# A change to a kernel

A Trainium2 kernel in raw Bass. Each change is traced through the code before it is run; then its result is given, and at the end why.

## The reference

~~~python
import numpy as np
import jax
import jax.numpy as jnp
def _softmax(x, axis=-1):
    return jax.nn.softmax(x, axis=axis)
def _gelu(x):
    return jax.nn.gelu(x, approximate=True)
def _silu(x):
    return jax.nn.silu(x)
def _sigmoid(x):
    return jax.nn.sigmoid(x)
def _layernorm(x, axis=-1, eps=1e-05):
    m = jnp.mean(x, axis=axis, keepdims=True)
    v = jnp.var(x, axis=axis, keepdims=True)
    return (x - m) / jnp.sqrt(v + eps)
def _scatter_add(tgt, idx, src, axis=0):
    return tgt.at[idx].add(src)
def _segment_sum(src, seg, n):
    return jax.ops.segment_sum(src, seg, n)
kernel_name = 'mk_seq_postln_d1_jaxref_r4_2034ee'
def setup_inputs(seed: int=0):
    np.random.seed(seed)
    _w = jnp.asarray
    def _L0_attn_setup():
        import jax, jax.numpy as jnp
        import numpy as np
        import math
        N_HEAD = 16
        N_EMBD = 256
        HEAD_D = N_EMBD // N_HEAD
        BASE = 2500
        def rope(Y):
            d = Y.shape[-1]
            t = Y.shape[-2]
            theta = BASE ** (-2.0 * jnp.arange(d // 2, dtype=Y.dtype) / d)
            theta2 = jnp.concatenate([theta, theta], axis=0)
            pos = jnp.arange(1, t + 1, dtype=Y.dtype)
            C = pos[:, None] * theta2[None, :]
            cos, sin = (jnp.cos(C), jnp.sin(C))
            Y2 = jnp.concatenate([-Y[..., d // 2:], Y[..., :d // 2]], axis=-1)
            return Y * cos + Y2 * sin
        key = jax.random.key(seed)
        ks = jax.random.split(key, 9)
        s = 0.02
        x = jax.random.normal(ks[0], (4, 512, N_EMBD), dtype=jnp.float32)
        Wq = jax.random.normal(ks[1], (N_EMBD, N_EMBD), dtype=jnp.float32) * s
        bq = jnp.zeros((N_EMBD,), dtype=jnp.float32)
        Wk = jax.random.normal(ks[2], (N_EMBD, N_EMBD), dtype=jnp.float32) * s
        bk = jnp.zeros((N_EMBD,), dtype=jnp.float32)
        Wv = jax.random.normal(ks[3], (N_EMBD, N_EMBD), dtype=jnp.float32) * s
        bv = jnp.zeros((N_EMBD,), dtype=jnp.float32)
        Wo = jax.random.normal(ks[4], (N_EMBD, N_EMBD), dtype=jnp.float32) * s
        bo = jnp.zeros((N_EMBD,), dtype=jnp.float32)
        return {'x': x, 'Wq': Wq, 'bq': bq, 'Wk': Wk, 'bk': bk, 'Wv': Wv, 'bv': bv, 'Wo': Wo, 'bo': bo}
    _L0_attn_in = _L0_attn_setup()
    def _L0_ffn_setup():
        import jax, jax.numpy as jnp
        import numpy as np
        D_IN, D_HID = (256, 1024)
        def _ternary(key, shape):
            return jax.random.randint(key, shape, -1, 2).astype(jnp.float32)
        def _tlin(x, w, s):
            return jnp.einsum('bsi,oi->bso', x, w) * s
        key = jax.random.key(seed)
        ks = jax.random.split(key, 12)
        inv = lambda fan: 1.0 / np.sqrt(fan).astype(np.float32)
        return {'x': jax.random.normal(ks[0], (4, 512, D_IN), dtype=jnp.float32), 'w1_w': _ternary(ks[1], (D_HID, D_IN)), 'w1_s': jax.random.uniform(ks[2], (D_HID,), dtype=jnp.float32) * inv(D_IN), 'w2_w': _ternary(ks[3], (D_HID, D_IN)), 'w2_s': jax.random.uniform(ks[4], (D_HID,), dtype=jnp.float32) * inv(D_IN), 'h1_w': _ternary(ks[5], (D_HID, D_HID)), 'h1_s': jax.random.uniform(ks[6], (D_HID,), dtype=jnp.float32) * inv(D_HID), 'h2_w': _ternary(ks[7], (D_HID, D_HID)), 'h2_s': jax.random.uniform(ks[8], (D_HID,), dtype=jnp.float32) * inv(D_HID), 'w3_w': _ternary(ks[9], (D_IN, D_HID)), 'w3_s': jax.random.uniform(ks[10], (D_IN,), dtype=jnp.float32) * inv(D_HID)}
    _L0_ffn_in = _L0_ffn_setup()
    _d = {'L0_attn_x': _L0_attn_in['x'], 'L0_attn_Wq': _L0_attn_in['Wq'], 'L0_attn_bq': _L0_attn_in['bq'], 'L0_attn_Wk': _L0_attn_in['Wk'], 'L0_attn_bk': _L0_attn_in['bk'], 'L0_attn_Wv': _L0_attn_in['Wv'], 'L0_attn_bv': _L0_attn_in['bv'], 'L0_attn_Wo': _L0_attn_in['Wo'], 'L0_attn_bo': _L0_attn_in['bo'], 'L0_ffn_w1_w': _L0_ffn_in['w1_w'], 'L0_ffn_w1_s': _L0_ffn_in['w1_s'], 'L0_ffn_w2_w': _L0_ffn_in['w2_w'], 'L0_ffn_w2_s': _L0_ffn_in['w2_s'], 'L0_ffn_h1_w': _L0_ffn_in['h1_w'], 'L0_ffn_h1_s': _L0_ffn_in['h1_s'], 'L0_ffn_h2_w': _L0_ffn_in['h2_w'], 'L0_ffn_h2_s': _L0_ffn_in['h2_s'], 'L0_ffn_w3_w': _L0_ffn_in['w3_w'], 'L0_ffn_w3_s': _L0_ffn_in['w3_s']}
    _x0 = _d['L0_attn_x']
    _d['L0_attn_x'] = jax.random.normal(jax.random.fold_in(jax.random.key(seed), 1), (1, 4096, 256), dtype=_x0.dtype)
    del _x0
    return _d
def reference(L0_attn_x, L0_attn_Wq, L0_attn_bq, L0_attn_Wk, L0_attn_bk, L0_attn_Wv, L0_attn_bv, L0_attn_Wo, L0_attn_bo, L0_ffn_w1_w, L0_ffn_w1_s, L0_ffn_w2_w, L0_ffn_w2_s, L0_ffn_h1_w, L0_ffn_h1_s, L0_ffn_h2_w, L0_ffn_h2_s, L0_ffn_w3_w, L0_ffn_w3_s):
    def _L0_attn_ref(x, Wq, bq, Wk, bk, Wv, bv, Wo, bo):
        import jax, jax.numpy as jnp
        import numpy as np
        import math
        N_HEAD = 16
        N_EMBD = 256
        HEAD_D = N_EMBD // N_HEAD
        BASE = 2500
        def rope(Y):
            d = Y.shape[-1]
            t = Y.shape[-2]
            theta = BASE ** (-2.0 * jnp.arange(d // 2, dtype=Y.dtype) / d)
            theta2 = jnp.concatenate([theta, theta], axis=0)
            pos = jnp.arange(1, t + 1, dtype=Y.dtype)
            C = pos[:, None] * theta2[None, :]
            cos, sin = (jnp.cos(C), jnp.sin(C))
            Y2 = jnp.concatenate([-Y[..., d // 2:], Y[..., :d // 2]], axis=-1)
            return Y * cos + Y2 * sin
        b, t, _ = x.shape
        def split_heads(y):
            return y.reshape(b, t, N_HEAD, HEAD_D).transpose(0, 2, 1, 3)
        q = split_heads(x @ Wq.T + bq)
        k = split_heads(x @ Wk.T + bk)
        v = split_heads(x @ Wv.T + bv)
        q, k = (rope(q), rope(k))
        scale = math.sqrt(HEAD_D)
        att = jnp.einsum('bhqd,bhkd->bhqk', q, k) / scale
        mask = jnp.tril(jnp.ones((t, t), dtype=bool))
        att = jnp.where(mask, att, -jnp.inf)
        att = jax.nn.softmax(att, axis=-1)
        y = jnp.einsum('bhqk,bhkd->bhqd', att, v)
        y = y.transpose(0, 2, 1, 3).reshape(b, t, N_EMBD)
        return y @ Wo.T + bo
    def _L0_ffn_ref(x, w1_w, w1_s, w2_w, w2_s, h1_w, h1_s, h2_w, h2_s, w3_w, w3_s):
        import jax, jax.numpy as jnp
        import numpy as np
        D_IN, D_HID = (256, 1024)
        def _ternary(key, shape):
            return jax.random.randint(key, shape, -1, 2).astype(jnp.float32)
        def _tlin(x, w, s):
            return jnp.einsum('bsi,oi->bso', x, w) * s
        h = jax.nn.silu(_tlin(x, w1_w, w1_s)) * _tlin(x, w2_w, w2_s)
        h = jax.nn.gelu(_tlin(h, h1_w, h1_s), approximate=False)
        h = jax.nn.gelu(_tlin(h, h2_w, h2_s), approximate=False)
        return _tlin(h, w3_w, w3_s)
    x = L0_attn_x
    x = _layernorm(x + _L0_attn_ref(x, L0_attn_Wq, L0_attn_bq, L0_attn_Wk, L0_attn_bk, L0_attn_Wv, L0_attn_bv, L0_attn_Wo, L0_attn_bo), axis=-1)
    x = _layernorm(x + _L0_ffn_ref(x, L0_ffn_w1_w, L0_ffn_w1_s, L0_ffn_w2_w, L0_ffn_w2_s, L0_ffn_h1_w, L0_ffn_h1_s, L0_ffn_h2_w, L0_ffn_h2_s, L0_ffn_w3_w, L0_ffn_w3_s), axis=-1)
    return x
_drawn_inputs = setup_inputs
def setup_inputs(seed=0):
    import zlib
    import numpy as np
    out = dict(_drawn_inputs(seed))
    spreads = {'L0_attn_bq': (0.0, 0.8),
     'L0_attn_bk': (0.0, 0.8),
     'L0_attn_bv': (0.0, 0.1),
     'L0_attn_bo': (0.0, 0.1)}
    factors = {'L0_attn_Wq': 8.0,
     'L0_attn_Wk': 8.0,
     'L0_attn_Wv': 8.0,
     'L0_ffn_w1_w': 8.0,
     'L0_ffn_w1_s': 8.0,
     'L0_ffn_w2_w': 8.0,
     'L0_ffn_w2_s': 8.0,
     'L0_ffn_h1_w': 8.0,
     'L0_ffn_h1_s': 8.0,
     'L0_ffn_h2_w': 8.0,
     'L0_ffn_h2_s': 8.0,
     'L0_ffn_w3_w': 8.0,
     'L0_ffn_w3_s': 8.0}
    for name, (base, spread) in spreads.items():
        noise = np.random.default_rng([zlib.crc32(name.encode()), seed]).standard_normal(out[name].shape)
        drawn = base * np.exp(spread * noise) if base else spread * noise
        out[name] = jnp.asarray(drawn.astype(out[name].dtype))
    for name, factor in factors.items():
        out[name] = (out[name] * factor).astype(out[name].dtype)
    return out
~~~

## The kernel

This version passes the check below. Parts that the changes do not touch are left out, as marked.

~~~python
import concourse.bass as bass
from concourse import mybir
from contextlib import ExitStack
import numpy as np
F32 = mybir.dt.float32
F32R = mybir.dt.float32r
BF16 = mybir.dt.bfloat16
ACT = mybir.ActivationFunctionType
ALU = mybir.AluOpType
AX = mybir.AxisListType
P = 128
T = 4096
D = 256
DH = D // P
HEADS = 16
HD = D // HEADS
CH = 512
NCH = T // CH
TPC = CH // P
NT = T // P
QUAD = 4
NQUAD = HEADS // QUAD
# ... lines 23 to 26 left out
PARTS = 3
TERMS = [(0, 0), (0, 1), (1, 0), (1, 1), (0, 2), (2, 0)]
SROWS = HD * len(TERMS)
TURN = -1
# ... lines 31 to 33 left out
RING_R = 4
RING_K = 3
RING_P = 4
MASKED = -1e30
EPS = 1e-5
def project(nc, io, qp_d, kp_d, v_d):
    with ExitStack() as ctx:
        def sb(name, shape, dt=F32):
            return ctx.enter_context(nc.sbuf_tensor("pr_" + name, shape, dt))
        def sem(name):
            return ctx.enter_context(nc.semaphore("pr_" + name))
# ... lines 45 to 63 left out
        v_ps = [ctx.enter_context(nc.psum_tensor(f"pr_v{i}", [P, 2, D], F32)) for i in range(2)]
# ... lines 65 to 80 left out
        def _(act):
            for dst, src in ((wq, "WqT"), (wk, "WkT"), (wv, "WvT")):
                act.dma_start(dst[:, :, :], io[src].rearrange("(c p) o -> p c o", p=P)).then_inc(weights_loaded, 16)
            act.dma_start(bias[:, :], io["bias"]).then_inc(weights_loaded, 16)
            act.dma_start(sign[:, :], io["sign"]).then_inc(weights_loaded, 16)
            act.dma_start(bv[:, :], io["bv"].partition_broadcast(P)).then_inc(weights_loaded, 16)
            def load(u, n):
                act.dma_start(xt[:, u, :, :], io["xT"][n]).then_inc(x_loaded[u], 16)
                act.dma_start(cos[:, u, :], io["cos"][n]).then_inc(tables_loaded[u], 16)
                act.dma_start(sin[:, u, :], io["sin"][n]).then_inc(tables_loaded[u], 16)
# ... lines 91 to 98 left out
        def _(pool):
            nc.gpsimd.memset(vals[:, :, :, :, :], 1.0).then_inc(v_ones, 1)
        @block.tensor
        def _(pe):
            pe.wait_ge(weights_ready, 6)
            with pe.Fori(0, NCH // 2) as it:
                for u in range(2):
                    pe.wait_ge(x_loaded[u], it * 16 + 16)
                    for i, (w, wr) in enumerate(((wq, wqr), (wk, wkr))):
                        for half in range(DH):
                            cols = slice(half * P, (half + 1) * P)
                            pe.wait_ge(pair_taken, it * 2 * PAIRS + PAIRS * u + DH * i + half + 1)
                            for bank, weight in ((main_ps[half], w), (rot_ps[half], wr)):
                                for c in range(DH):
                                    last = nc.tensor.matmul(bank[:, :], weight[:, c, cols], xt[:, u, c, :],
                                                            start=(c == 0), stop=(c == DH - 1))
                            last.then_inc(pair_ready, 1)
                        pe.wait_ge(v_taken, it * 4 + 2 * u + i + 1)
                        for j in range(2):
                            tile = slice((2 * i + j) * P, (2 * i + j + 1) * P)
                            for c in range(DH):
                                last = nc.tensor.matmul(v_ps[i][:, j, :], xt[:, u, c, tile], wv[:, c, :],
                                                        start=(c == 0), stop=(c == DH - 1))
                        last.then_inc(v_ready, 1)
        @block.vector
        def _(dve):
# ... lines 125 to 141 left out
            with dve.Fori(0, NCH // 2) as it:
                for u in range(2):
                    dve.wait_ge(tables_loaded[u], it * 32 + 32)
                    for i in range(2):
                        for half in range(DH):
# ... lines 147 to 153 left out
                            nc.vector.scalar_tensor_tensor(out=t2[:, :], in0=rot_ps[s][:, :],
                                                           scalar=bias[:, b0 + DH:b0 + DH + 1], in1=sin[:, u, :],
                                                           op0=ALU.add, op1=ALU.mult).then_inc(pair_taken, 1)
                            dve.wait_ge(pair_taken, it * 2 * PAIRS + m + 1 + 2)
                            nc.vector.tensor_tensor(full[:, :], t1[:, :], t2[:, :], ALU.add).then_inc(step, 1)
# ... lines 159 to 171 left out
                        for j in range(2):
                            last = nc.vector.tensor_tensor(
                                vals[:, i, j, :, 0:HD], v_ps[i][:, j, :].rearrange("p (h d) -> p h d", d=HD),
                                bv[:, :].rearrange("p (h d) -> p h d", d=HD), ALU.add)
                        last.then_inc(v_taken, 1)
        @block.sync
        def _(sp):
# ... lines 179 to 198 left out
def attend_plan():
    blocks = []
    for quad in range(NQUAD):
        blocks += [(quad, c) for c in (range(NCH) if quad % 2 == 0 else reversed(range(NCH)))]
    units = [(n, i, h, s) for n, (_, c) in enumerate(blocks) for i in range(TPC) for h in range(QUAD) for s in range(c + 1)]
    groups = [(n, j) for n, (_, c) in enumerate(blocks) for j in range(TPC * (c + 1))]
    last_unit = {x[0]: k for k, x in enumerate(units)}
    turn_after = {min(k + TURN_LAG, len(units) - 1): n for n, k in last_unit.items()}
    rows = []
    for k, x in enumerate(units):
        rows.append(x)
        if k in turn_after:
            rows.append((turn_after[k], TURN, 0, 0))
    return blocks, rows, groups
def row_width(c, i, s):
    return CH if s < c else (i + 1) * P
def key_start(c, j):
    return max(0, j * P - c * CH)
def rows_before_keys(blocks, rows, groups):
    turn_at = {n: r for r, (n, i, _, _) in enumerate(rows) if i == TURN}
    size = [QUAD * TPC * (c * CH + (TPC + 1) * P // 2) for _, c in blocks]
    total = sum(size)
    before, r, row_cols, key_cols, start = [], 0, 0, 0, 0
    for n, j in groups:
        c = blocks[n][1]
        for h in range(QUAD):
            if (j, h) == (0, 0):
                start = key_cols
            rise = size[n + 1] if n + 1 < NQUAD * NCH else 0
            goal = min(total, start + size[n] + SLACK + (key_cols - start) * rise // size[n])
            while r < len(rows) and (row_cols < goal or rows[r][1] == TURN):
                m, i, _, s = rows[r]
                row_cols += 0 if i == TURN else row_width(blocks[m][1], i, s)
# ... lines 232 to 234 left out
            key_cols += CH - key_start(c, j)
    assert r == len(rows)
    return before
def attend(nc, io, qp_d, kp_d, v_d, max_d, o_d, front, prep):
    blocks, rows, groups = attend_plan()
    before = rows_before_keys(blocks, rows, groups)
    NB = len(blocks)
    NG = len(groups)
    last_row = {n: r for r, (n, i, _, _) in enumerate(rows) if i != TURN}
# ... lines 244 to 249 stand in the diff
    rows_done = min(g for g in range(NG) if before[QUAD * g + QUAD - 1] == len(rows))
    with ExitStack() as ctx:
        def sb(name, shape, dt=F32):
            return ctx.enter_context(nc.sbuf_tensor("at_" + name, shape, dt))
        def sem(name):
            return ctx.enter_context(nc.semaphore("at_" + name))
        qst = [front.qst, sb("q_stack1", [P, NCH, QUAD, CH], BF16)]
        kst = [front.kst, sb("k_stack1", [P, QUAD, T], BF16)]
        vq = [front.vq, sb("values1", [P, NT * QUAD * VW + 32 - VW])]
        probs = sb("probs", [P, RING_P, QUAD, CH])
        outs = sb("outs", [P, 2, CH])
        ident32, mask32 = front.ident32, front.mask32
        ident = sb("ident", [P, P], BF16)
        mask = sb("mask", [P, P], BF16)
        segmax = sb("segmax", [P, 2, QUAD * TPC, NCH])
        negmax = sb("negmax", [P, QUAD * TPC])
        maxrest = sb("maxrest", [P, QUAD * TPC])
        maxparts = sb("maxparts", [P, 2, PARTS, QUAD * TPC], BF16)
        maxrows = sb("maxrows", [MR, 2, P], BF16)
        row_ps = [ctx.enter_context(nc.psum_tensor(f"at_row{i}", [P, CH], F32)) for i in range(RING_R)]
        key_ps = [ctx.enter_context(nc.psum_tensor(f"at_key{i}", [P, CH], F32)) for i in range(RING_K)]
        o_ps = ctx.enter_context(nc.psum_tensor("at_o", [P, CH], F32))
        consts_loaded = sem("consts_loaded")
        consts_ready = sem("consts_ready")
# ... lines 274 to 276 left out
        stacks_loaded = [sem(f"stacks_loaded{q}") for q in range(NQUAD)]
        values_loaded = [sem(f"values_loaded{q}") for q in range(NQUAD)]
        rows_ready = sem("rows_ready")
        rows_taken = sem("rows_taken")
        split = sem("split")
        maxparts_ready = sem("maxparts_ready")
        max_spilled = sem("max_spilled")
# ... lines 284 to 289 stand in the diff
        block = ctx.enter_context(nc.Block())
        @block.gpsimd
        def _(pool):
            def load(u, quad):
                q_v = qp_d.rearrange("a (q h d) n t -> a q d h n t", q=NQUAD, d=HD)
                k_v = kp_d.rearrange("a (q h d) n t -> a q d h (n t)", q=NQUAD, d=HD)
                for r, (qa, ka) in enumerate(TERMS):
                    part = slice(r * HD, (r + 1) * HD)
                    for h in range(QUAD):
                        pool.dma_start(qst[u][part, :, h, :], q_v[qa, quad, :, h]).then_inc(stacks_loaded[quad], 16)
                    pool.dma_start(kst[u][part, :, :], k_v[ka, quad]).then_inc(stacks_loaded[quad], 16)
            def load_values(u, quad):
                pool.dma_start(vq[u][:, 0:NT * QUAD * VW], v_d[quad].rearrange("p n i e -> p (n i e)")
                               ).then_inc(values_loaded[quad], 16)
            load_values(0, 0)
            for u in range(2):
                nc.gpsimd.memset(vq[u][:, NT * QUAD * VW:], 0.0).then_inc(pad_ready, 1)
                pool.wait_ge(pad_ready, u + 1)
                nc.gpsimd.memset(kst[u][SROWS:SROWS + PARTS, :, :], 1.0).then_inc(ones_ready[u], 1)
                pool.wait_ge(ones_ready[u], 1)
# ... lines 310 to 321 stand in the diff
            q_v = qp_d.rearrange("a (q h d) n t -> a q d n h t", q=NQUAD, d=HD)
            k_v = kp_d.rearrange("a (q h d) n t -> a q d n h t", q=NQUAD, d=HD)
            def load_first(c):
                for r, (qa, ka) in enumerate(TERMS):
                    part = slice(r * HD, (r + 1) * HD)
                    sp.dma_start(qst[0][part, c, :, :], q_v[qa, 0, :, c]).then_inc(first_loaded[c], 16)
                    sp.dma_start(kst[0][part, :, c * CH:(c + 1) * CH], k_v[ka, 0, :, c]).then_inc(first_loaded[c], 16)
            def store_max(n):
                u, c = blocks[n][0] % 2, blocks[n][1]
                sp.wait_ge(rows_taken, turn_at[n] + 1)
# ... lines 332 to 334 left out
                    sp.wait_ge(max_stored[n % 4], 16 * (n // 4))
                sp.dma_start(qst[u][SROWS:SROWS + PARTS, c, :, :].rearrange("a h t -> a (h t)"), max_d[n]
                             ).then_inc(max_stored[n % 4], 16)
            def store_out(n):
                quad, c = blocks[n]
                sp.wait_ge(out_taken, n + 1)
                sp.dma_start(o_d[c, quad, :, :], outs[:, n % 2, :]).then_inc(out_stored[n % 2], 16)
            load_first(0)
            sp.dma_start(ident32[:, :], io["ident"]).then_inc(consts_loaded, 16)
            sp.dma_start(mask32[:, :], io["mask"]).then_inc(consts_loaded, 16)
            for c in range(1, FIRST_AHEAD):
                load_first(c)
            done = 0
            for g in range(NG):
                for h in range(QUAD):
                    for r in range(done, before[QUAD * g + h]):
                        n, i, _, _ = rows[r]
                        if i == TURN:
                            store_max(n)
                            if n + FIRST_AHEAD < NCH:
                                load_first(n + FIRST_AHEAD)
                    done = before[QUAD * g + h]
                if g in out_after:
                    n = out_after[g]
                    store_out(n)
                    if n == prep_block:
                        sp.wait_ge(prep.filled, 1)
                        prep.load_consts(sp)
                    if n == prep_block + 1:
                        sp.wait_ge(out_stored[prep_block % 2], 16 * (prep_block // 2 + 1))
                        prep.load(sp, 0)
                if g == rows_done:
                    prep.spread(sp, 0)
            prep.store_x1(sp, 0)
# ... lines 369 to 371 left out
        def _(pe):
            def row_unit(r):
                n, i, h, s = rows[r]
                if r >= RING_R:
                    pe.wait_ge(rows_taken, r - RING_R + 1)
                bank = row_ps[r % RING_R]
                if i == TURN:
                    pe.wait_ge(maxparts_ready, n + 1)
                    nc.tensor.matmul(bank[0:MR, 0:P], maxparts[:, n % 2, :, :].rearrange("p a r -> p (a r)"), ident[:, :],
                                     start=True, stop=True).then_inc(rows_ready, 1)
                    return
                quad, c = blocks[n]
                u = quad % 2
                w = row_width(c, i, s)
                last = nc.tensor.matmul(bank[:, 0:w], qst[u][0:SROWS, c, h, i * P:(i + 1) * P],
                                        kst[u][0:SROWS, h, s * CH:s * CH + w], start=True, stop=(s < c))
                if s == c:
                    last = nc.tensor.matmul(bank[:, w - P:w], mask[:, :], ident[:, :], start=False, stop=True)
                last.then_inc(rows_ready, 1)
            def key_unit(g, h):
                n, j = groups[g]
                quad, c = blocks[n]
                u = quad % 2
                m = QUAD * g + h
                q0 = key_start(c, j)
                if m >= RING_K:
# ... lines 398 to 406 stand in the diff
                quad, c = blocks[n]
                u = quad % 2
                q0 = key_start(c, j)
                if j == 0 and n > 0:
                    pe.wait_ge(out_taken, n)
# ... lines 412 to 417 stand in the diff
                                            probs[:, g % RING_P, h, q0:CH], start=(j == 0), stop=(g == last_group[n]))
                last.then_inc(probs_used, 1)
            pe.wait_ge(consts_ready, 2)
            pe.wait_ge(pad_ready, 2)
            done = 0
            for g, (n, j) in enumerate(groups):
                for h in range(QUAD):
                    for r in range(done, before[QUAD * g + h]):
                        m, i, head, s = rows[r]
                        if (i, head, s) == (0, 0, 0):
                            quad, c = blocks[m]
                            if quad == 0:
                                pe.wait_ge(first_loaded[c], 12 * 16)
                            elif m % NCH == 0:
                                pe.wait_ge(stacks_loaded[quad], 30 * 16)
# ... lines 433 to 442 left out
                if i == 0:
                    pe.wait_ge(rows_taken, len(rows))
                if 0 <= i < TPC:
                    prep.project(pe, 0, i, row_ps[i // 2])
                if i == 12:
                    prep.turn(pe, 0, row_ps)
            values(NG - 1)
        @block.vector
        def _(dve):
            def segment(r):
                n, i, h, s = rows[r]
                w = row_width(blocks[n][1], i, s)
                dve.wait_ge(rows_ready, r + 1)
                nc.vector.tensor_reduce(segmax[:, n % 2, h * TPC + i, s:s + 1], row_ps[r % RING_R][:, 0:w],
                                        op=ALU.max, axis=AX.X).then_inc(rows_taken, 1)
            def finish(n):
                c = blocks[n][1]
                dve.wait_ge(rows_taken, last_row[n] + 1)
                nc.vector.tensor_reduce(negmax[:, :], segmax[:, n % 2, :, 0:c + 1], op=ALU.max, axis=AX.X, negate=True
                                        ).then_inc(split, 1)
                dve.wait_ge(split, 4 * n + 1)
                nc.vector.tensor_copy(maxparts[:, n % 2, 0, :], negmax[:, :]).then_inc(split, 1)
                dve.wait_ge(split, 4 * n + 2)
                nc.vector.tensor_tensor(maxrest[:, :], negmax[:, :], maxparts[:, n % 2, 0, :], ALU.subtract).then_inc(split, 1)
                dve.wait_ge(split, 4 * n + 3)
                nc.vector.tensor_copy(maxparts[:, n % 2, 1, :], maxrest[:, :]).then_inc(split, 1)
                dve.wait_ge(split, 4 * n + 4)
                nc.vector.tensor_tensor(maxparts[:, n % 2, 2, :], maxrest[:, :], maxparts[:, n % 2, 1, :], ALU.subtract
                                        ).then_inc(maxparts_ready, 1)
            def take_turn(r):
                n = rows[r][0]
                dve.wait_ge(rows_ready, r + 1)
                if n >= 2:
                    dve.wait_ge(max_spilled, 16 * (n - 1))
                nc.vector.tensor_copy(maxrows[:, n % 2, :], row_ps[r % RING_R][0:MR, 0:P]).then_inc(rows_taken, 1)
            dve.wait_ge(consts_loaded, 32)
            nc.vector.tensor_copy(ident[:, :], ident32[:, :]).then_inc(consts_ready, 1)
            nc.vector.tensor_copy(mask[:, :], mask32[:, :]).then_inc(consts_ready, 1)
            for r, (n, i, _, _) in enumerate(rows):
                if i == TURN:
                    take_turn(r)
                else:
                    segment(r)
                    if r == last_row[n]:
                        finish(n)
                        if n == NB - 2:
                            prep.invert_den(dve, 0)
            prep.scale(dve, 0)
            dve.wait_ge(prep.filled, 2)
            dve.wait_ge(prep.consts_loaded, prep.CONSTS)
            prep.norm(dve, 0, row_ps)
            for i, (high, low) in enumerate((front.w1, front.w2)):
                dve.wait_ge(prep.w_loaded[i], 16)
                split_weight(dve, high[:, :, :], low[:, :, :], front.w_raw[i][:, :, :], prep.w_split, 2 * i)
                if i == 0:
                    prep.split_x1t(dve, 0, row_ps)
        @block.scalar
        def _(act):
            def take_out(n):
                act.wait_ge(probs_used, last_group[n] + 1)
# ... lines 503 to 505 left out
            for g, (n, j) in enumerate(groups):
                q0 = key_start(blocks[n][1], j)
                if g >= RING_P:
                    act.wait_ge(probs_used, g - RING_P + 1)
                for h in range(QUAD):
                    m = QUAD * g + h
                    act.wait_ge(keys_ready, m + 1)
                    nc.scalar.activation(probs[:, g % RING_P, h, q0:CH], key_ps[m % RING_K][:, q0:CH], ACT.Exp
                                         ).then_inc(probs_ready, 1)
                if g in out_after:
                    take_out(out_after[g])
class Front:
    def __init__(self, nc, ctx):
        W = DH * F
        STACK = NCH * QUAD * CH // 2
        VALUES = (NT * QUAD * VW + 32 - VW + 7) // 8 * 8
        X1T = 2 * DH * CH
        SMALL = 2 * P + 4 * FK + D + 64
        base = -(-nc.sbuf_base // 32) * 32
        ctx.enter_context(nc.sbuf_tensor("fr_words", [P, 2 * STACK + VALUES + 2 * X1T + SMALL], F32))
        def place(name, at, shape, dt=F32):
            return nc.alloc_sbuf_tensor_at("fr_" + name, shape, dt, offset=base + 4 * at)
        def sem(name):
            return ctx.enter_context(nc.semaphore("fr_" + name))
        self.qst = place("q_stack", 0, [P, NCH, QUAD, CH], BF16)
        self.kst = place("k_stack", STACK, [P, QUAD, T], BF16)
        self.vq = place("values", 2 * STACK, [P, NT * QUAD * VW + 32 - VW])
        self.w1 = [place(f"w1_{a}", k * W, [P, DH, F], F32R) for k, a in enumerate("hl")]
        self.w2 = [place(f"w2_{a}", (2 + k) * W, [P, DH, F], F32R) for k, a in enumerate("hl")]
        self.w_raw = [place("w1_raw", W, [P, DH, F]), place("w2_raw", 3 * W, [P, DH, F])]
        at = 4 * W
        self.o = place("o", at, [P, 2, NQUAD, CH])
        self.x = place("x", at + 2 * NQUAD * CH, [P, 2, TPC, D])
        self.recip = place("recip", at + 2 * NQUAD * CH + 2 * TPC * D, [P, NQUAD, CH])
        self.x1 = place("x1", 2 * STACK, [P, TPC, D])
        self.wo = place("wo", 2 * STACK + TPC * D, [P, NQUAD, D])
        self.h2w_high = place("h2w_h", 0, [P, FK, F], F32R)
        self.h2w_raw = place("h2w_raw", FK * F, [P, FK, F])
        self.h2w_low = place("h2w_l", FK * F, [P, FK, F], F32R)
        at = 2 * STACK + VALUES
        self.x1t = [place(f"x1t{u}", at + u * X1T, [P, 2, DH, CH], F32R) for u in range(2)]
        self.h2f = [place("h2f_a", at, [P, FK // 2, CH]), place("h2f_b", 2 * STACK, [P, FK // 2, CH])]
        at += 2 * X1T
        self.ident32 = place("ident32", at, [P, P])
        self.mask32 = place("mask32", at + P, [P, P])
        at += 2 * P
        self.s1, self.s2, self.hs = [place(n, at + k * FK, [P, FK]) for k, n in enumerate(("s1", "s2", "hs"))]
        at += 4 * FK
        self.bo = place("bo", at, [P, D])
        at += D
        self.stats = place("stats", at, [P, TPC, 6])
        self.mv = place("mv", at + 24, [P, TPC, 2])
        self.var = place("var", at + 32, [P, TPC])
        self.power = place("power", at + 40, [P, TPC])
        self.rstd = place("rstd", at + 48, [P, TPC])
# ... lines 561 to 567 left out
class Prepare:
    def __init__(self, nc, ctx, io, front, o_d, x1_d, den_d):
        def sem(name):
            return ctx.enter_context(nc.semaphore("pp_" + name))
        self.nc, self.io, self.front = nc, io, front
# ... lines 573 to 575 left out
        self.consts_loaded = sem("consts_loaded")
# ... lines 577 to 595 left out
    def fill(self, pool):
        front = self.front
        self.nc.gpsimd.memset(front.wo[:, :, :], 0.0).then_inc(self.filled, 1)
        pool.wait_ge(self.filled, 1)
        self.nc.gpsimd.memset(front.power[:, :], -0.5).then_inc(self.filled, 1)
        pool.wait_ge(self.filled, 2)
    def load_consts(self, queue):
        front, io = self.front, self.io
        for i, name in enumerate(("w1T", "w2T")):
            queue.dma_start(front.w_raw[i][:, :, :], io[name].rearrange("(c p) f -> p c f", p=P)).then_inc(self.w_loaded[i], 16)
        queue.dma_start(front.bo[:, :], io["bo"].partition_broadcast(P)).then_inc(self.consts_loaded, 16)
        for dst, src in ((front.s1, "s1"), (front.s2, "s2"), (front.hs, "hs1")):
            queue.dma_start(dst[:, :], io[src]).then_inc(self.consts_loaded, 16)
        for h in range(QUAD):
            queue.dma_start(front.wo[32 * h:32 * h + HD, :, :],
                            io["WoT"].rearrange("(q h d) o -> h d q o", q=NQUAD, d=HD)[h]).then_inc(self.consts_loaded, 16)
    CONSTS = 16 * (4 + QUAD)
    def load(self, queue, n):
        u, c = n % 2, NCH - 1 - n
        queue.dma_start(self.den[:, u, :], self.o_d[c].rearrange("q (h e) t -> q h e t", e=32)[:, :, HD, :]
                        .rearrange("q h (a b) -> q h a b", b=HEADS * CH // P)).then_inc(self.den_loaded[u], 16)
        queue.dma_start(self.front.o[:, u, :, :], self.o_d[c].rearrange("q p t -> p q t")).then_inc(self.o_loaded[u], 16)
        queue.dma_start(self.front.x[:, u, :, :], self.io["x"].rearrange("(n i p) d -> n p i d", i=TPC, p=P)[c]
                        ).then_inc(self.x_loaded[u], 16)
    def spread(self, queue, n):
# ... lines 621 to 624 left out
        if n > 0:
            queue.wait_ge(self.y_ready, NQUAD * n)
# ... lines 627 to 636 left out
    def project(self, pe, n, i, bank):
        tile = slice(i * P, (i + 1) * P)
        pe.wait_ge(self.y_ready, NQUAD * (n + 1))
        for q in range(NQUAD):
            last = self.nc.tensor.matmul(bank[:, (i % 2) * D:(i % 2 + 1) * D], self.front.o[:, n % 2, q, tile],
                                         self.front.wo[:, q, :], start=(q == 0), stop=(q == NQUAD - 1))
        if i % 2:
            last.then_inc(self.proj_ready, 1)
    def turn(self, pe, n, banks):
        pe.wait_ge(self.x1_ready, TPC * (n + 1))
        for c in range(DH):
            for i in range(TPC):
                last = self.nc.tensor.transpose(banks[c][:, i * P:(i + 1) * P], self.front.x1[:, i, c * P:(c + 1) * P],
                                                self.front.ident32[:, :])
            last.then_inc(self.turned, 1)
# ... lines 652 to 654 left out
    def scale(self, dve, n):
# ... lines 656 to 662 left out
    def norm(self, dve, n, banks):
        nc, front, u = self.nc, self.front, n % 2
# ... lines 665 to 669 left out
        for i in range(TPC):
            if i % 2 == 0:
                dve.wait_ge(self.proj_ready, 2 * n + i // 2 + 1)
            last = nc.vector.tensor_tensor(x1[:, i, :], banks[i // 2][:, (i % 2) * D:(i % 2 + 1) * D], front.bo[:, :], ALU.add)
        last.then_inc(self.step, 1)
        dve.wait_ge(self.step, n * self.NORM + 1)
        nc.vector.tensor_tensor(x1[:, :, :], x1[:, :, :], front.x[:, u, :, :], ALU.add).then_inc(self.step, 1)
        dve.wait_ge(self.step, n * self.NORM + 2)
        for i in range(TPC):
            last = nc.vector.bn_stats(stats[:, i, :], x1[:, i, :])
        last.then_inc(self.step, 1)
        dve.wait_ge(self.step, n * self.NORM + 3)
        dve.sem_inc(self.stats_passed, 1)
        for i in range(TPC):
            last = nc.vector.bn_aggr(mv[:, i, :], stats[:, i, :])
        last.then_inc(self.step, 1)
        dve.wait_ge(self.step, n * self.NORM + 4)
        nc.vector.tensor_scalar(front.var[:, :], mv[:, :, 1], EPS, None, ALU.add).then_inc(self.var_ready, 1)
# ... lines 688 to 699 left out
def widen(nc, io, h2_d, front, prep):
    with ExitStack() as ctx:
        def sb(name, shape, dt=F32):
            return ctx.enter_context(nc.sbuf_tensor("wi_" + name, shape, dt))
        def sem(name):
            return ctx.enter_context(nc.semaphore("wi_" + name))
# ... lines 706 to 727 left out
        def _(pool):
# ... lines 729 to 731 left out
        def _(sp):
            prep.load(sp, 1)
            for n in range(NCH):
# ... lines 735 to 738 left out
                if n == NCH - 1:
                    sp.wait_ge(prep.turned, DH * NCH)
                    sp.wait_ge(prep.x1_stored, 16 * NCH)
                    for c in range(FK):
                        sp.dma_start(front.h2w_raw[:, c, :], io["h2T"][c * P:(c + 1) * P, :]).then_inc(front.h2w_loaded, 16)
# ... lines 744 to 754 left out
            sp.wait_ge(prep.x1_stored, 16 * NCH)
        @block.tensor
        def _(pe):
            def product(bank, w, moving, count, cols):
                m = 0
                for c in range(count):
                    for a, b in ((0, 0), (0, 1), (1, 0)):
                        last = nc.tensor.matmul(bank[:, :], w[a][:, c, cols], moving(b, c),
# ... lines 763 to 765 left out
            for n in range(NCH):
                x1t = front.x1t[n % 2]
                pe.wait_ge(prep.x1t_ready, DH * (n + 1))
# ... lines 769 to 776 left out
                for k in range(FK):
                    if n + 1 < NCH and k == 4:
                        pe.wait_ge(prep.x1t_ready, DH * (n + 1))
# ... lines 780 to 793 left out
        def _(act):
            for k in range(FK):
                act.dma_start(h1w_raw[:, :, k * P:(k + 1) * P],
                              io["h1T"].rearrange("(c p) f -> p c f", p=P)[:, :, k * P:(k + 1) * P]).then_inc(h1w_loaded[k], 16)
            act.wait_ge(prep.consts_loaded, prep.CONSTS)
# ... lines 799 to 810 left out
        def _(dve):
# ... lines 812 to 843 left out
def narrow(nc, io, x1_d, h2_d, out, front):
    with ExitStack() as ctx:
        def sb(name, shape, dt=F32):
            return ctx.enter_context(nc.sbuf_tensor("na_" + name, shape, dt))
        def sem(name):
            return ctx.enter_context(nc.semaphore("na_" + name))
# ... lines 850 to 867 left out
        hb = [ctx.enter_context(nc.psum_tensor(f"na_h{i}", [P, CH], F32)) for i in range(4)]
        yb = [ctx.enter_context(nc.psum_tensor(f"na_y{i}", [P, CH], F32)) for i in range(2)]
        consts_loaded = sem("consts_loaded")
# ... lines 871 to 900 left out
        def _(pool):
# ... lines 902 to 907 left out
        def _(sp):
            sp.dma_start(hs[:, :], io["hs2"]).then_inc(consts_loaded, 16)
            sp.dma_start(s3[:, :], io["s3"].partition_broadcast(P)).then_inc(consts_loaded, 16)
# ... lines 911 to 929 left out
        def _(pe):
# ... lines 931 to 933 left out
            def body(n, u, prepare, fetch):
                for k in range(FK):
# ... lines 936 to 938 left out
                    for c in range(FK):
                        if k == 0:
                            pe.wait_ge(h2_ready, n * FK + (c + 1))
                        for a, b in ((0, 0), (0, 1), (1, 0)):
                            last = nc.tensor.matmul(hb[k % 4][:, :], h2w[a][:, c, cols], h2[b][:, c, :],
                                                    start=(m == 0), stop=(m == 3 * FK - 1))
                            m += 1
                    last.then_inc(hid_ready, 1)
                pe.wait_ge(weight_split, 2)
                for i in range(TPC):
                    tile = slice(i * P, (i + 1) * P)
                    m = 0
                    for c in range(FK):
                        if i == 0:
                            pe.wait_ge(h3_ready, n * FK + (c + 1 + 2))
                        for a, b in ((0, 0), (0, 1), (1, 0)):
                            last = nc.tensor.matmul(yb[i // 2][:, (i % 2) * D:(i % 2 + 1) * D], h3[b][:, c, tile],
                                                    w3[a][:, c, :], start=(m == 0), stop=(m == 3 * FK - 1))
                            m += 1
                    if i % 2:
                        last.then_inc(y_ready, 1)
            chunks(pe, body)
        @block.scalar
        def _(act):
            act.dma_start(w3_raw[:, :, :], io["w3T"].rearrange("(c p) o -> p c o", p=P)).then_inc(w3_loaded, 16)
            act.sem_inc(hid_taken, 4)
            act.wait_ge(consts_loaded, 32)
# ... lines 966 to 973 left out
        def _(dve):
# ... lines 975 to 983 left out
            def body(n, u, prepare, fetch):
# ... lines 985 to 995 left out
                for i in range(TPC):
                    if i % 2 == 0:
                        dve.wait_ge(y_ready, n * 2 + (i // 2 + 1 + 2))
                    last = nc.vector.tensor_tensor(y[:, i, :], yb[i // 2][:, (i % 2) * D:(i % 2 + 1) * D], s3[:, :],
                                                   ALU.mult)
                last.then_inc(step, 1)
                dve.wait_ge(step, n * NORM + 1)
                nc.vector.tensor_tensor(y[:, :, :], y[:, :, :], x1[:, :, :], ALU.add).then_inc(y_scaled, 1)
                dve.wait_ge(y_scaled, n + 1)
                for i in range(TPC):
                    last = nc.vector.bn_stats(stats[:, i, :], y[:, i, :])
                last.then_inc(step, 1)
                dve.wait_ge(step, n * NORM + 2)
                dve.sem_inc(stats_passed, 1)
                for i in range(TPC):
                    last = nc.vector.bn_aggr(mv[:, i, :], stats[:, i, :])
                last.then_inc(step, 1)
                dve.wait_ge(step, n * NORM + 3)
                nc.vector.tensor_scalar(var[:, :], mv[:, :, 1], EPS, None, ALU.add).then_inc(var_ready, 1)
# ... lines 1015 to 1017 left out
                                            ALU.subtract, ALU.mult).then_inc(out_ready, 1)
            split_h2(0, 0)
            dve.wait_ge(consts_loaded, 32)
            dve.wait_ge(w3_loaded, 16)
            split_weight(dve, w3[0][:, :, :], w3[1][:, :, :], w3_raw[:, :, :], weight_split, 0)
            chunks(dve, body)
_SHAPES = {
    "x": [T, D], "xT": [NCH, P, DH, CH], "cos": [NCH, P, CH], "sin": [NCH, P, CH],
    "WqT": [D, D], "WkT": [D, D], "WvT": [D, D], "WoT": [D, D],
    "bias": [P, 4 * DH], "sign": [P, 1], "bv": [D], "bo": [D],
    "ident": [P, P], "mask": [P, P],
    "w1T": [D, F], "w2T": [D, F], "h1T": [F, F], "h2T": [F, F], "w3T": [F, D],
    "s1": [P, FK], "s2": [P, FK], "hs1": [P, FK], "hs2": [P, FK], "s3": [D],
}
def build(nc, io, out):
    qp_d = nc.dram_tensor("q_parts", [PARTS, D, NCH, CH], BF16, kind="Internal").ap()
    kp_d = nc.dram_tensor("k_parts", [PARTS, D, NCH, CH], BF16, kind="Internal").ap()
    v_d = nc.dram_tensor("values", [NQUAD, P, NCH, TPC, QUAD * VW], F32, kind="Internal").ap()
    max_d = nc.dram_tensor("maxima", [NQUAD * NCH, PARTS, QUAD * CH], BF16, kind="Internal").ap()
    o_d = nc.dram_tensor("outputs", [NCH, NQUAD, P, CH], F32, kind="Internal").ap()
    x1_d = nc.dram_tensor("x1", [NCH, P, TPC, D], F32, kind="Internal").ap()
    h2_d = nc.dram_tensor("hidden2", [NCH, P, FK, CH], F32, kind="Internal").ap()
    den_d = nc.dram_tensor("denominators", [NCH, NQUAD, QUAD, CH], F32, kind="Internal").ap()
    with ExitStack() as ctx:
        front = Front(nc, ctx)
        prep = Prepare(nc, ctx, io, front, o_d, x1_d, den_d)
        project(nc, io, qp_d, kp_d, v_d)
        attend(nc, io, qp_d, kp_d, v_d, max_d, o_d, front, prep)
        widen(nc, io, h2_d, front, prep)
        narrow(nc, io, x1_d, h2_d, out, front)
def shape_constants():
    theta = np.float32(2500.0) ** (np.float32(-2.0) * np.arange(HD // 2, dtype=np.float32) / np.float32(HD))
    angle = np.arange(1, T + 1, dtype=np.float32)[None, :] * np.tile(theta, P // (HD // 2))[:, None]
    tables = {k: f(angle).astype(np.float32).reshape(P, NCH, CH).transpose(1, 0, 2)
              for k, f in (("cos", np.cos), ("sin", np.sin))}
    p = np.arange(P)
    return dict(
        tables,
        sign=np.where(p % HD < HD // 2, -1.0, 1.0).astype(np.float32)[:, None],
        ident=np.eye(P, dtype=np.float32),
        mask=np.where(p[:, None] > p[None, :], MASKED, 0.0).astype(np.float32),
    )
def kernel(**inputs):
    import concourse.bacc as bacc
    from concourse.bass_utils import run_bass_kernel_spmd
    a = {k: np.asarray(v) for k, v in inputs.items()}
    x = a["L0_attn_x"].reshape(T, D)
    def exchanged(b):
        return b.reshape(HEADS, 2, HD // 2)[:, ::-1].reshape(D)
    def columns(v):
        return v.reshape(-1, P).T
    arrays = dict(
# ... lines 1070 to 1072 left out
        bias=np.concatenate([columns(v) for b in ("L0_attn_bq", "L0_attn_bk") for v in (a[b], exchanged(a[b]))], axis=1),
# ... lines 1074 to 1079 left out
    arrays = {"in_" + k: np.ascontiguousarray(v) for k, v in arrays.items()}
    nc = bacc.Bacc("TRN2", target_bir_lowering=False, num_devices=1)
    io = {k: nc.dram_tensor("in_" + k, s, F32, kind="ExternalInput").ap() for k, s in _SHAPES.items()}
    out = nc.dram_tensor("out", [T, D], F32, kind="ExternalOutput").ap()
    build(nc, io, out)
    result = run_bass_kernel_spmd(nc, [arrays], core_ids=[0])
    return result.results[0]["out"].reshape(1, T, D)
~~~

## The check

Each version is built for the chip and then run in the instruction-level simulator with its race detector on. The run must end, and the outputs must be finite and agree with the reference within bounds. A version can fail by a data race, a semaphore race, a deadlock, NaN or inf, wrong values, a read of memory that it has not written, or a refusal by the build. The simulator fills memory that was never written with NaN and refuses most reads of bytes that still belong to an earlier tile. The race detector takes semaphore waits and drains, with what follows from them, as order. Queue order serves between TensorE's matmuls and transposes, except in the row-tile case below; on another engine it does not order a compute instruction's write after an earlier compute instruction's read, whatever the distance. It also counts as data races, when nothing orders them, two engines on one PSUM bank and 32-partition quadrant, reads included; two matmuls from different row tiles of one tiling mode into one bank and quadrant; and two Pool instructions in which different Q7 cores both read or both write the same 16 partitions, the cores being counted from each operand's start partition. A wait on an engine's compute instruction covers its earlier compute instructions. Most reads of SBUF or PSUM bytes last written under another tensor's name are refused, padding included.

## Change 1, to the kernel above

~~~diff
--- before.py
+++ after.py
@@ -244,6 +244,7 @@
     turn_at = {n: r for r, (n, i, _, _) in enumerate(rows) if i == TURN}
     last_group = {n: g for g, (n, _) in enumerate(groups)}
     out_after = {min(g + 1, NG - 1): n for n, g in last_group.items()}
+    masked_at = {g: k for k, g in enumerate(g for g, (n, j) in enumerate(groups) if j >= TPC * blocks[n][1])}
     MR = PARTS * QUAD * TPC
     PREP_QUAD = NQUAD - 1
     prep_block = blocks.index((PREP_QUAD, NCH - 1))
@@ -284,6 +285,7 @@
         max_stored = [sem(f"max_stored{i}") for i in range(4)]
         keys_ready = sem("keys_ready")
         probs_ready = sem("probs_ready")
+        probs_masked = sem("probs_masked")
         probs_used = sem("probs_used")
         out_taken = sem("out_taken")
         out_stored = [sem(f"out_stored{i}") for i in range(2)]
@@ -310,12 +312,22 @@
             pool.wait_ge(first_loaded[NCH - 1], 12 * 16)
             load(1, 1)
             load_values(1, 1)
-            for quad in range(2, NQUAD):
-                pool.wait_ge(probs_used, last_group[(quad - 1) * NCH - 1] + 1)
-                load(quad % 2, quad)
-                load_values(quad % 2, quad)
-            pool.wait_ge(probs_used, last_group[PREP_QUAD * NCH - 1] + 1)
-            prep.fill(pool)
+            zero = pool.to_reg(0.0)
+            for n, (quad, c) in enumerate(blocks):
+                if n % NCH == 0 and quad >= 1:
+                    pool.wait_ge(probs_used, last_group[quad * NCH - 1] + 1)
+                    if quad + 1 < NQUAD:
+                        load((quad + 1) % 2, quad + 1)
+                        load_values((quad + 1) % 2, quad + 1)
+                    if quad == PREP_QUAD:
+                        prep.fill(pool)
+                for j in range(TPC * c, TPC * (c + 1)):
+                    g = last_group[n] - TPC * (c + 1) + 1 + j
+                    q0 = key_start(c, j)
+                    pool.wait_ge(probs_ready, QUAD * (g + 1))
+                    nc.gpsimd.affine_select(probs[:, g % RING_P, :, q0:q0 + P], probs[:, g % RING_P, :, q0:q0 + P],
+                                            pattern=[[0, QUAD], [1, P]], compare_op=ALU.is_ge, fill=zero, base=0,
+                                            channel_multiplier=-1).then_inc(probs_masked, 1)
             prep.inverse_root(pool, 0)
         @block.sync
         def _(sp):
@@ -398,9 +410,7 @@
                     pe.wait_ge(probs_ready, m - RING_K + 1)
                 bank = key_ps[m % RING_K]
                 last = nc.tensor.matmul(bank[:, q0:CH], kst[u][0:SROWS + PARTS, h, j * P:(j + 1) * P],
-                                        qst[u][0:SROWS + PARTS, c, h, q0:CH], start=True, stop=(j < TPC * c))
-                if j >= TPC * c:
-                    last = nc.tensor.matmul(bank[:, q0:q0 + P], ident[:, :], mask[:, :], start=False, stop=True)
+                                        qst[u][0:SROWS + PARTS, c, h, q0:CH], start=True, stop=True)
                 last.then_inc(keys_ready, 1)
             def values(g):
                 n, j = groups[g]
@@ -412,6 +422,8 @@
                 if j == 0 and n % NCH == 0:
                     pe.wait_ge(values_loaded[quad], 16)
                 pe.wait_ge(probs_ready, QUAD * (g + 1))
+                if g in masked_at:
+                    pe.wait_ge(probs_masked, masked_at[g] + 1)
                 for h in range(QUAD):
                     at = j * QUAD * VW + h * VW
                     last = nc.tensor.matmul(o_ps[32 * h:32 * h + 32, q0:CH], vq[u][:, at:at + 32],
~~~

### Trace

1. The diff, hunk by hunk.
- Hunk 1: adds `masked_at`, which numbers the groups with `j >= TPC * c` in group order.
- Hunk 2: adds semaphore `probs_masked`.
- Hunk 3: rewrites the Pool loop over `blocks`. It touches `probs_used`, `probs_ready`, `probs_masked`, `qst`/`kst`/`vq` loads and `prep.fill`, and adds an in-place `affine_select` on `probs[:, g % RING_P, :, q0:q0 + P]`.
- Hunk 4: removes the mask matmul into `key_ps[m % RING_K][:, q0:q0 + P]`; the score matmul gets `stop=True`. No wait goes with it.
- Hunk 5: `values(g)` waits on `probs_masked`.

2. Numbering. Block n with chunk c has 4(c+1) groups, the last 4 diagonal. Block 0 (c=0): g=0..3, `last_group`=3, and `last_group[n] - TPC * (c + 1) + 1 + j` gives 3-4+1+j = 0..3. Block 1 (c=1): g=4..11, j=4..7 gives 11-8+1+j = 8..11, with `masked_at` 4..7. Block 8 (quad 1, c=7): g=144..175, diagonal 172..175, `masked_at` 32..35. Block 31 (c=0): g=572..575, `masked_at` 124..127. Pool increments `probs_masked` once per select in that same order, so `masked_at[g] + 1` is select g's own count. The indices agree.

3. Predicate. Partition p is the key j·128+p and the column t is the query c·512+q0+t, with q0 = j·128 − c·512 on the diagonal. With `base=0`, `channel_multiplier=-1` and `pattern=[[0, QUAD], [1, P]]` the expression is t − p, and `is_ge` keeps key ≤ query. The removed `mask` held `MASKED` where p > t, the same triangle. The Trainium skill does not say how `affine_select` or `to_reg` is encoded; the shape [128, 4, 128] matches the pattern. `probs` is SBUF, so the operand is legal for GpSimd.

4. Is the select ordered after its writer? ACT increments `probs_ready` once per head, and Pool waits for `QUAD * (g + 1)`: 4 for g=0, 36 for g=8, 2304 for g=575. All four heads of columns q0:CH are then written under the name `probs`. That orders the read.

5. Is it ordered against slot reuse? ACT rewrites slot g%4 for g+4 after `act.wait_ge(probs_used, g - RING_P + 1)`, which is the completion of `values(g)`, and that waited on `probs_masked`. Select g therefore precedes the rewrite. The previous tenant's reader `values(g-4)` precedes the ACT write of g and so precedes the select too.

6. Pool neighbours. Consecutive selects use different slots (g=0..3 use slots 0..3). Do selects g and g+4 on one slot, as g=572 after g=568 at the end of quad 3, lack order? Select 568 → `probs_masked` → `values(568)` → `probs_used` → ACT writes 572 → `probs_ready` → select 572. The chain is complete. Each operand starts at partition 0 and covers 128 partitions, so each Q7 core keeps the same 16 partitions. The same holds for the earlier memsets of `vq` and `prep.fill`; the `kst` memsets starting at partition 96 are each followed by `pool.wait_ge(ones_ready[u], 1)`.

7. Loads. Old: quad 2 after `last_group[7] + 1` = 144, quad 3 after `last_group[15] + 1` = 288, fill after `last_group[23] + 1` = 432. New: n=8 waits 144 and loads quad 2 into u=0; n=16 waits 288 and loads quad 3 into u=1; n=24 waits 432, loads nothing and fills. The thresholds and buffers are identical.

8. Can Pool block PE in a cycle? Before select 0 Pool passes `pool.wait_ge(first_loaded[NCH - 1], 12 * 16)`. Formerly `values(0)` needed nothing of Pool beyond that line; now it does, through `probs_masked` ≥ 1. So `load_first(7)` must be issued without `values(0)`.

9. When is `load_first(7)` issued? SP issues `for c in range(1, FIRST_AHEAD)` up front and the rest after `store_max(n)` under `if n + FIRST_AHEAD < NCH`. `FIRST_AHEAD` is defined in lines left out. The printed staging has an effect only for `FIRST_AHEAD` < 8, in which case chunk 7 follows `store_max(7 - FIRST_AHEAD)`, which waits for `rows_taken` ≥ `turn_at[n] + 1`.

10. What precedes that on SP? `out_after` maps min(3+1, NG−1) = 4 to block 0, so after g=4 SP runs `store_out(0)` with `sp.wait_ge(out_taken, 1)`. `take_out(0)` waits for `probs_used` ≥ 4, which needs `values(0..3)`, which need selects 0..3, which sit behind `first_loaded[7]`. If the turn row of block 7−`FIRST_AHEAD` is not within `before[19]`, SP blocks before issuing `load_first(7)`.

11. Which turns fall within `before[19]`? `size[n]` = 16·(512c+320): 5120, 13312, 21504, 29696. At g=0, h=0 the goal is 5120+`SLACK`. At g=4 (block 1, j=0), start=5120 and the goal at h=3 is 5120+13312+`SLACK`+1536·21504//13312 = 20913+`SLACK`. Rows of blocks 0 and 1 total 18432 columns; block 2 ends at 39936. So, unless `SLACK` is near 19000 or more, only the turns of blocks 0 and at most 1 are placed by then. `SLACK` and `TURN_LAG` are also left out.

12. PE gives the same bound. `values(0)` must be issued before the key units of g=4 can drain, because ACT waits for `probs_used` ≥ 1 before writing slot 0 again, and the key ring holds 3 banks. The line that issues `values(g)` is left out, but the final `values(NG - 1)` shows a lag of one group. PE therefore stops at `values(0)` near g=1, with rows issued to about 5120+`SLACK`+(1280+1536)·13312//5120 ≈ 12441+`SLACK` columns, short of 18432 for a modest `SLACK`. With such a `SLACK` only turn 0 has then run.

13. The cycle. PE in `values(0)` waits for `probs_masked` ≥ 1; Pool waits for `first_loaded[7]` ≥ 192; SP waits for a later turn row through `rows_taken`, or for `out_taken` ≥ 1; both need PE to pass `values(0)`. It is broken only when `FIRST_AHEAD` is 7 or 8, or 6 with a large `SLACK`. For smaller values it closes on every schedule, at the first group.

14. Numerics, should the cycle be absent. The row path keeps its mask, so the subtracted maximum covers causal keys only, and `ACT.Exp` now sees unmasked scores minus that maximum. q and k have variance 256·0.16²+0.64 ≈ 7.2, so a score has standard deviation about 7.2·4/4 ≈ 7. Overflow of fp32 needs a difference above 88; for the first queries the difference has deviation about 10, so 88 is near nine deviations. An inf is improbable, and the select would overwrite it with `fill=zero`.

15. PSUM. Each key unit is now one matmul with `start=True, stop=True` that increments `keys_ready` itself, and the bank reuse wait `m - RING_K + 1` stays. Accumulation bits play no further part there.

16. Weighing. The races close through steps 4 to 6 and the values through steps 3 and 14. The new dependence of `values(0)` on Pool code placed behind `first_loaded[NCH - 1]` meets an SP queue that releases chunk 7 only as PE advances. The staged form of `load_first` makes the cycle the expected case, and it is met before any exponential could matter to an output. A deadlock is forecast.

Verdict before the run: it deadlocks (chance of passing: 13 in 100).

### Result

The version produced NaN or inf.

~~~text
NonfiniteError: dt.float32@at_key0_set:[[512, 128], [1, 512]]_acted has 2 nonfinite elements, 0.0030517578125%
~~~

## Trying a fix

Step 14 named it and judged it improbable: `ACT.Exp` overflowed on unmasked scores in `key_ps[0]`, `at_key0`, 2 of 128 × 512 elements, before `fill=zero` could act. The exponent needs clamping first. The patch also removes the Pool wait of step 13's likely cycle.

~~~diff
--- before.py
+++ after.py
@@ -287,4 +287,5 @@
         probs_ready = sem("probs_ready")
         probs_masked = sem("probs_masked")
+        scores_clamped = sem("scores_clamped")
         probs_used = sem("probs_used")
         out_taken = sem("out_taken")
@@ -310,5 +311,4 @@
                 nc.gpsimd.memset(kst[u][SROWS:SROWS + PARTS, :, :], 1.0).then_inc(ones_ready[u], 1)
                 pool.wait_ge(ones_ready[u], 1)
-            pool.wait_ge(first_loaded[NCH - 1], 12 * 16)
             load(1, 1)
             load_values(1, 1)
@@ -523,6 +523,10 @@
                     m = QUAD * g + h
                     act.wait_ge(keys_ready, m + 1)
-                    nc.scalar.activation(probs[:, g % RING_P, h, q0:CH], key_ps[m % RING_K][:, q0:CH], ACT.Exp
-                                         ).then_inc(probs_ready, 1)
+                    scores = key_ps[m % RING_K][:, q0:CH]
+                    if g in masked_at:
+                        nc.scalar.activation(scores, scores, ACT.Relu, scale=-1.0).then_inc(scores_clamped, 1)
+                        act.wait_ge(scores_clamped, QUAD * masked_at[g] + h + 1)
+                    nc.scalar.activation(probs[:, g % RING_P, h, q0:CH], scores, ACT.Exp,
+                                         scale=-1.0 if g in masked_at else 1.0).then_inc(probs_ready, 1)
                 if g in out_after:
                     take_out(out_after[g])
~~~

`Relu` of the negated score, then `Exp` with scale -1, gives exp(min(score, 0)), so no exponential exceeds 1; causal scores are at most zero but for rounding. The wait on `scores_clamped` orders the pair, and `probs_ready` still guards the bank. Without the wait on `first_loaded`, quad 1 loads at once into its own buffers and Pool reaches select 0. The left-out lines remain the risk; a pass is likely. Chance of passing: 77 in 100.

The patched version deadlocked.

~~~text
DeadlockException: Deadlock detected!
simulate(): machine quiescent with 46 timeline(s) still parked — deadlock:
  core 0 I-1081: parked on SemWait { wait: SyncWait { sync_type: semaphore, id: 176, ant_name: Some("at_probs_ready"), wait_mode: sem_ge_imm, wait_value: Some(2292), wait_reg: None }, receive_overhead_ns: 35 }
  core 0 I-1083: parked on DeviceAcquire { device: Engine { engine: Pool, component: WAIT_STAGE }, role: OTHER, parts: DeviceParts { mask: 65535, mode: 0 } }
  core 0 I-1085: parked on DeviceAcquire { device: Engine { engine: Pool, component: WAIT_STAGE }, role: OTHER, parts: DeviceParts { mask: 65535, mode: 0 } }
  core 0 I-1087: parked on DeviceAcquire { device: Engine { engine: Pool, component: WAIT_STAGE }, role: OTHER, parts: DeviceParts { mask: 65535, mode: 0 } }
[cut]
~~~

### A second try, on top of the first

The overflow is gone: the run passed 572 groups, and a second fault that it hid now shows. Pool's wait for `at_probs_ready` 2292 is QUAD × 573: the select of g = 572, first of block 31. The rest is Pool queued behind it, then the list is cut. The likely stop is PE's `prep.turn`, at `i == 12` behind the keys of g = 571, since the select of 571 was passed. It waits for `x1_ready`, hence for DVE's `norm`, which likely needs the root that `prep.inverse_root` takes after `var_ready`. Change 1 left that call behind all selects, so select 572, PE and DVE close a cycle. The root must precede block 31; there it waits only for `norm`, fed by the projections at `i` 0 to 3.

~~~diff
--- before.py
+++ after.py
@@ -322,4 +322,6 @@
                     if quad == PREP_QUAD:
                         prep.fill(pool)
+                if n == NB - 1:
+                    prep.inverse_root(pool, 0)
                 for j in range(TPC * c, TPC * (c + 1)):
                     g = last_group[n] - TPC * (c + 1) + 1 + j
@@ -329,5 +331,4 @@
                                             pattern=[[0, QUAD], [1, P]], compare_op=ALU.is_ge, fill=zero, base=0,
                                             channel_multiplier=-1).then_inc(probs_masked, 1)
-            prep.inverse_root(pool, 0)
         @block.sync
         def _(sp):
~~~

The run shows that Pool gets through the select of 571 without `prep.turn`, so the root can be taken there, and select 572 then follows once PE goes on. `fill` ran seven blocks earlier, so `power` is set. The risk is a left-out wait in `inverse_root` or `norm` on a later group, or a fault after attention. No increment or count changes, so a pass is likely. Chance of passing: 86 in 100.

The patched version passed the check.

The run passed, so clamp and root placement bear out both causes, though the patched version was not run on a chip. `Relu` cures the overflow and keeps the mask matmul off PE. The clamp adds a second ScalarE pass and wait per diagonal head. "waits only for `norm`" guesses at left-out lines, and so does PE's stop in `prep.turn`, since the printed part of the message names no PE instruction; no run tested removing the `first_loaded` wait alone.

## Why change 1 failed

The deciding rule comes from the message: the check applies to the activation's result, not only to the final output. The maximum subtracted through the `PARTS` rows covers causal keys only, because `row_unit` keeps its mask; a future key is not bounded by it. Before the change the mask matmul added `MASKED` to such scores ahead of `ACT.Exp`.

By the code, `values(g)` waits for the select, which puts `fill=zero` on exactly those entries, so the inf would likely not reach an output on a chip (not run); the clamp would then serve only the check.

The second fault's rule is queue order: Pool carries out its waits in program order, so work that PE needs before a group's key units must stand ahead of that group's select. Before the change Pool had no selects, and `prep.inverse_root(pool, 0)` came straight after `prep.fill(pool)`, with no wait for a later group of attention between them.

The trace in hindsight. Step 14 reached the line and dismissed it: "An inf is improbable, and the select would overwrite it". It assumed that an overwritten inf does not count, and that `x` is independent of `Wq`. They are drawn from `fold_in(jax.random.key(seed), 1)` and `ks[1]`, likely the same stream (not run). Then token t < 256 has one q component near 0.16·256 ≈ 41, and its scores in the head that holds that component deviate by about 28, not 7. The unit is then likely m = 0, whose earliest queries have the fewest causal keys.

Step 16 misranked: `values(0)` waits for `probs_ready` ≥ 4, so the `Exp` calls of g = 0 precede the forecast stall. If the unit was m = 0, the first run leaves the cycle of step 13 untested. The later runs do too, since the patched version has no `first_loaded` wait on Pool.

Step 7 compared the loads and `fill`, but not `prep.inverse_root`, which the change left behind the selects of the last quad.

Step 12 miscounted: at g = 1, h = 3 `key_cols` is 2048 + 1152 = 3200, so the goal is 13440 + `SLACK`. Step 13's "on every schedule" is too strong: for a smaller `FIRST_AHEAD` a large enough `SLACK` would also place the needed turn ahead of `values(0)`.

To carry over. When a causal mask moves from before `Exp` to after it while the subtracted maximum stays causal, treat the exponent of masked entries as unbounded, since the check rejects an inf at the activation even if it is overwritten later. Rank that first `Exp` against any suspected stall by which comes first. When waits are added to an engine's queue, check what every call behind them was free to do before.
